# A change to a kernel

A Trainium2 kernel in raw Bass. Each change is traced through the code before it is run; then its result is given, and at the end why.

## The inputs

From the reference program:

~~~python
kernel_name = 'mk_gnn_resnorm_d2_gnn_r64_b9f274'
~~~

The reference program's inputs, by name, type and shape:

~~~text
x: float32 [100000, 128]
src: int32 [25000]
dst: int32 [25000]
edge_attr_3: float32 [25000, 3]
L0_gnn_W1: float32 [128, 131]
L0_gnn_b1: float32 [128]
L0_gnn_W2: float32 [128, 256]
L1_gnn_Wq: float32 [3, 128, 128]
L1_gnn_bq: float32 [3, 128]
L1_gnn_Wk: float32 [3, 128, 128]
L1_gnn_bk: float32 [3, 128]
L1_gnn_Wv: float32 [3, 128, 128]
L1_gnn_bv: float32 [3, 128]
L1_gnn_Ws: float32 [3, 128, 128]
L1_gnn_bs: float32 [3, 128]
~~~

## The kernel

This version passes the check below. Parts that the changes do not touch are left out, as marked.

~~~python
import numpy as np
import concourse.bass as bass
from concourse import mybir
from concourse.alu_op_type import AluOpType as ALU
from contextlib import ExitStack
FP32 = mybir.dt.float32
BF16 = mybir.dt.bfloat16
I32 = mybir.dt.int32
U8 = mybir.dt.uint8
ACT = mybir.ActivationFunctionType
N_NODES, N_EDGES, D = 100000, 25000, 128
P = 128
J = 4
T = P * J
NT = -(-N_EDGES // T)
NC = NT * J
NS = NC * P
HC = NC // 2
LAYERS = 3
DENSE_TILES = -(-N_NODES // T)
UNROLL = 4
FIRST = -UNROLL
SPLIT = 96
SKIP_AT = LAYERS * (D + 1)
LAST_AT = SKIP_AT + LAYERS * D
# ... lines 26 to 31 stand in the diff
EPS = 1e-5
SKIP = 1.0e6
def iterations_end(last):
# ... lines 35 to 43 stand in the diff
SRC_NODES = -2
DST_NODES = SRC_NODES + node_count(SRC_FIRST, SRC_LAST, src_nodes)
# ... lines 46 to 49 left out
GC = J * max(GROUPS)
MASKS = 7
LAG = max(GROUPS) + 9
LAYER_END = [NT + LAG + 4] * (LAYERS - 1) + [NT + 10]
# ... lines 54 to 63 stand in the diff
    g = [g for g in range(NG) if i == GROUP_FIRST[g + 1] - 1 + phase]
    return g[0] if g else None
def gnn_program(nc, x, xsrc_idx, xdst_idx, slot_ids, dst_pad, wT, w1a, w1b, w2a, w2b,
                wqT, wkT, bq, wv, bv, ws, bs, bs_col, which_part, out):
    ctx = ExitStack()
    with ctx:
        def sb(name, shape, dt=FP32):
            return ctx.enter_context(nc.sbuf_tensor(name, shape, dt))
        def pb(name, shape=(P, 512), dt=FP32):
            return ctx.enter_context(nc.psum_tensor(name, list(shape), dt))
        def sem(name):
            return ctx.enter_context(nc.semaphore(name))
# ... lines 76 to 84 stand in the diff
        lanes_d = nc.dram_tensor("lanes_d", (NC, MASKS * P), FP32).ap()
        link_d = nc.dram_tensor("link_d", (3, 2 * NC), FP32).ap()
        cross_d = nc.dram_tensor("cross_d", (1, 2 * NC), FP32).ap()
# ... lines 88 to 104 left out
        logit_c = sb("logit_c", [P, NC])
        alpha_c = sb("alpha_c", [P, NC])
# ... lines 107 to 115 left out
        ob = sb("ob", [P, 2, J, D])
        stat = sb("stat", [P, 2, J, 6])
        mv = sb("mv", [P, 2, 2, J, 2])
# ... lines 119 to 126 stand in the diff
        sel = sb("sel", [P, 2, J, P])
        zcol = sb("zcol", [P, 1])
# ... lines 129 to 132 left out
        va, vb, vc, vd = (scratch[0:HC, n * 2 * P:(n + 1) * 2 * P].rearrange("c (k e) -> c k e", k=2) for n in range(4))
        fixrest = scratch[0:HC, 0:2 * (D + 1)].rearrange("c (k f) -> c k f", k=2)
        fixparts = scratch.bitcast(BF16)[0:HC, 4 * (D + 1):(4 + 2 * FIX) * (D + 1)].rearrange("c (n k f) -> c n k f", n=FIX, k=2)
        lastcols, change = (g1T.rearrange("p a n -> p (a n)")[:, n * NC:(n + 1) * NC] for n in range(2))
        shared = ctx.enter_context(ExitStack())
        def phase(name, shape, dt=FP32):
# ... lines 139 to 147 stand in the diff
        bseg = sb("bseg", [P, 4, J, 2, P], U8)
# ... lines 149 to 153 left out
        lane_f, lane_m, lane_e, lane_z, lane_a = (sb(f"lane_{n}", [P, P]) for n in "fmeza")
        links = sb("links", [1, 3, 2 * GC + 2])
        row_link, row_reset, row_once = (links[:, n, :] for n in range(3))
        row_mz = sb("row_mz", [1, 2, 2 * GC + 1])
# ... lines 158 to 165 left out
        last = phase("last", h)
        linkc = phase("linkc", [HC, 2, 3, 2])
        crossc = phase("crossc", [HC, 2, 2])
        di, dp, dn = phase("di", h, I32), phase("dp", h, I32), phase("dn", h, I32)
# ... lines 170 to 183 left out
        scat_all = logit_c.bitcast(I32)
        dst_last = sb("dst_last", [1, NT], I32)
        need = sb("need", [1, 2, NT])
# ... lines 187 to 195 stand in the diff
        o_out = [sem(f"o_out{k}") for k in range(2)]
# ... lines 197 to 199 left out
        act_root, act_out = sem("act_root"), sem("act_out")
# ... lines 201 to 242 stand in the diff
                on = [0 <= i - s < NT for s in range(-8, 20)]
                if not nodes(i):
                    step(i, i % UNROLL, lambda s: on[s + 8], (0, 0, lambda s: False))
# ... lines 246 to 249 left out
        def settle(eng):
            eng.sem_inc(s_passed, 1)
# ... lines 252 to 254 left out
        def count(base, t, k=1):
            return t * k + (base + k)
        def slot_count(base, t, u, ring, by=16):
            return (t - u) * (by // ring) + (base + by)
        def node_slots(ring, u):
            return 16 * len(range(u, DENSE_TILES, ring))
        def in_slot(ring, u, phases, by=16):
            return by * phases * len(range(u, NT, ring))
# ... lines 263 to 281 left out
        def node_pe(pe, i, u, on, y_bank=1):
# ... lines 283 to 409 left out
        def node_zy(dve, i, u, on, y_bank=1):
# ... lines 411 to 480 left out
        def edge_minus_mean(dve, s, k, i, u, on, chain, at):
# ... lines 482 to 485 left out
            elif on(s):
# ... lines 487 to 506 stand in the diff
        t_e, t_v = ([sem(f"T_{w}{n}") for n in range(m)] for w, m in (("pe", 4), ("dve", 3)))
        act_eT = sem("act_eT")
        ag_in = [sem(f"ag_in{k}") for k in range(4)]
        ah_out = [sem(f"ah_out{k}") for k in range(4)]
        a_e, a_v = sem("A_pe"), sem("A_dve")
        b_e, b_v = ([sem(f"B_{w}{n}") for n in range(m)] for w, m in (("pe", 3), ("dve", 3)))
        relu_ready = sem("relu_ready")
        bi_in = [sem(f"bi_in{k}") for k in range(4)]
# ... lines 515 to 521 stand in the diff
        terms_clear = sem("terms_clear")
# ... lines 523 to 529 left out
        def wait_all(eng, pairs):
            for s, n in pairs:
# ... lines 532 to 540 stand in the diff
                return done
            return (done + [(e1_out[k], in_slot(2, k, l + 2)) for k in range(2)]
                    + [(b_v[1], 4 * NT * (l + 1)), (relu_ready, NT * (l + 1))])
        def layer_steps(l, step):
            n = LAYER_NODES[l]
            for i in range(FIRST, LAYER_END[l]):
# ... lines 547 to 549 left out
                else:
                    seen = [0 <= n - s < DENSE_TILES for s in range(-8, 20)]
                    step(i, lambda s: on[s + 8], (n, n % UNROLL, lambda s: seen[s + 8]))
                    n += 1
        def out_steps(step):
# ... lines 555 to 561 stand in the diff
                    step(i, i % UNROLL, lambda s: on[s + 8], (n, n % UNROLL, lambda s: seen[s + 8]))
                    n += 1
            assert n >= DENSE_TILES + 10
# ... lines 565 to 604 left out
        def _(sp):
            for a, b in ((wqT_s, wqT), (wkT_s, wkT)):
                sp.dma_start(a[:, :, :], b).then_inc(s_w, 16)
            sp.dma_start(bq_s[:, :], bq).then_inc(s_w, 16)
            sp.dma_start(bias_raw[:, SKIP_AT:LAST_AT], bass.AP(bs.tensor, 0, [[0, SPLIT], [1, LAYERS * D]])).then_inc(s_b, 16)
            sp.dma_start(bias_rest[:, 0:LAYERS * D], bass.AP(bv.tensor, 0, [[0, SPLIT], [1, LAYERS * D]])).then_inc(s_b, 16)
# ... lines 611 to 616 stand in the diff
                node_load(sp, *node)
                if i == SRC_FIRST:
                    sp.dma_start(bvcol_s[:, :], bv.rearrange("l d -> d l"), allow_slow_non_contiguous=True).then_inc(s_seg, 16)
# ... lines 620 to 624 left out
                    sp.dma_start(dst_last[:, :], bass.AP(dst_pad.tensor, T, [[0, 1], [T, NT]]),
                                 allow_slow_non_contiguous=True).then_inc(need_in, 16)
# ... lines 627 to 636 stand in the diff
                if i == 2:
                    sp.wait_ge(scat_ready, 1)
                    sp.dma_start(scat_d.rearrange("t p j -> p t j"),
                                 idx_all[:, :].rearrange("p (t j) -> p t j", j=J)).then_inc(s_scout, 16)
# ... lines 641 to 645 left out
                if i == 10 and on(0):
                    for n in range(3):
# ... lines 648 to 660 stand in the diff
                        sp.wait_ge(s_e[1], count(0, t - 2))
                        settle(sp)
# ... lines 663 to 665 left out
                    for n in range(3):
                        sp.dma_start(wt[n * 3 * ATTRS:(n + 1) * 3 * ATTRS, k, :], attr_d[:, bass.ds(t * T, T)]).then_inc(
# ... lines 668 to 678 left out
                if on(6):
# ... lines 680 to 685 left out
                    sp.dma_start(edge_rows(U[2], t, NS), r2[:, k]).then_inc(S_out[3][k], 16)
                node_store(sp, *node)
            edge_node_steps(src_step, SRC_FIRST, SRC_LAST, SRC_NODES, src_nodes)
            wait_all(sp, src_end)
            sp.dma_start(cross2_b[:, :, :].rearrange("p c k -> p (c k)"), cross_d.broadcast_to([P, 2 * NC])).then_inc(cross_in, 16)
            def dst_step(i, u, on, node):
                node_load(sp, *node)
# ... lines 693 to 705 stand in the diff
                if on(-1):
                    t, k = i + 1, (u + 1) % 4
                    if not isinstance(t, int) or t >= 4:
# ... lines 709 to 742 stand in the diff
                             ).then_inc(s_fixbias, 16)
                def layer_step(i, on, node, l=l):
                    b0, fused = l * NT, l < LAYERS - 1
                    node_load(sp, *node)
                    if i == FIRST + 2:
                        sp.wait_ge(s_fixd, 2 * (l + 1))
                        for n in range(FIX):
                            sp.dma_start(bass.AP(fix_d[l].tensor, n * NC * (D + 1), [[D + 1, HC], [HC * (D + 1), 2], [1, D + 1]]),
# ... lines 751 to 762 stand in the diff
                            sp.wait_ge(a_e, count(b0, t - 2))
                        sp.dma_start(ends[FIX:2 * FIX, k, :], tail_d[:, t * T:(t + 1) * T].broadcast_to([FIX, T])).then_inc(
# ... lines 765 to 767 left out
                    if on(2):
                        t, k = i - 2, (i - 2) % 4
                        sp.wait_ge(ag_in[k], slot_count(in_slot(4, k, l, 64), t, k, 4, 64))
# ... lines 771 to 819 left out
        def _(gp):
            gp.memset(ident[:, :], 0.0).then_inc(s_id, 1)
            gp.wait_ge(s_id, 1)
            gp.affine_select(out=ident[:, :], in_=ident[:, :], compare_op=ALU.not_equal, fill=1.0, base=0,
                             pattern=[[-1, P]], channel_multiplier=1).then_inc(s_id, 1)
            gp.memset(one[:, :], 1.0).then_inc(s_id, 1)
# ... lines 826 to 881 stand in the diff
            for t in range(NT):
# ... lines 883 to 887 left out
                for j in range(J):
                    gp.indirect_dma_start(out, bass.IndirectOffsetOnAxis(scat_all[:, t * J + j:t * J + j + 1], 0),
                                          hT[:, t * T + j * P:t * T + (j + 1) * P], None, bounds_check=N_NODES - 1,
                                          oob_is_err=False).then_inc(s_fin[t % 2], 16)
            wait_all(gp, [(s_fin[k], in_slot(2, k, 1, 64)) for k in range(2)])
        @block.tensor
        def _(pe):
# ... lines 895 to 903 left out
            def src_step(i, u, on, node):
# ... lines 905 to 978 left out
            def dst_step(i, u, on, node):
                if on(7):
                    t, k = i - 7, (u - 7) % 2
                    pe.wait_ge(edge_ready, count(0, t))
                    if on(8):
                        pe.wait_ge(act_hT, count(0, t - 1))
                    for j in range(J):
                        mm = nc.tensor.transpose(bank[7][:, j * P:(j + 1) * P], e1[:, k, j, :], ident[:, :])
# ... lines 987 to 993 stand in the diff
                        mm = nc.tensor.transpose(bank[3][:, j * P:(j + 1) * P], er[:, k4, j, 0:D], ident[:, :])
                    mm.then_inc(t_e[0], 1)
                node_pe(pe, *node)
                if on(1):
                    t, k, k4 = i - 1, (u - 1) % 2, (u - 1) % 4
                    pe.wait_ge(rows_in[k4], slot_count(0, t, k4, 4))
                    pe.wait_ge(t_v[0], count(0, t))
                    if on(3):
                        pe.wait_ge(t_v[1], count(0, t - 2, 4))
                    for j in range(J):
                        mm = nc.tensor.matmul(bank[4 + 2 * k][:, j * P:(j + 1) * P], rr[:, k4, j, :], sel[:, k, j, :],
                                              start=True, stop=True)
                    mm.then_inc(t_e[1], 1)
                if on(3):
                    t, k = i - 3, (u - 3) % 2
                    pe.wait_ge(act_eT, count(0, t))
                    pe.wait_ge(t_v[1], count(0, t, 4))
                    if on(4):
                        pe.wait_ge(t_v[2], (t - 1) * 5 + 1)
                    for j in range(J):
                        c = slice(j * P, (j + 1) * P)
                        nc.tensor.matmul(bank[5][:, c], eT[:, k, c], w2a_s[:, :], start=True, stop=False)
                        mm = nc.tensor.matmul(bank[5][:, c], g1T[:, k, c], w2b_s[:, :], start=False, stop=True)
                    mm.then_inc(t_e[2], 1)
# ... lines 1018 to 1111 left out
            def out_step(i, u, on, node):
                l = LAYERS - 1
                b0 = l * NT
                if on(1):
                    t, k, k4 = i - 1, (i - 1) % 2, (i - 1) % 4
# ... lines 1117 to 1141 left out
        def _(act):
            def edge_out(k, y, rows):
                for j in range(J):
                    op = nc.scalar.activation(rows[:, j, :], y[:, j, :], ACT.Identity,
                                              scale=eri[:, k, j:j + 1], bias=ebias[:, k, j:j + 1])
                op.then_inc(edge_ready, 1)
            def scale_rows(rows, t):
                for j in range(J):
# ... lines 1150 to 1155 stand in the diff
                if i == -2:
                    act.wait_ge(parts_ready, 1)
                    for n in range(3):
# ... lines 1159 to 1165 stand in the diff
                        act.wait_ge(s_e[2], count(0, i - 2))
# ... lines 1167 to 1169 left out
                if on(2):
                    act.wait_ge(s_v[0], (i - 1) * 5)
# ... lines 1172 to 1190 left out
                if on(5):
                    t, k = i - 5, (u - 5) % 2
                    act.wait_ge(s_e[5], count(0, t))
                    if on(7):
                        act.wait_ge(S_out[2][k], slot_count(0, t - 2, k, 2))
                    nc.scalar.activation(r1[:, k], chunk_rows(bank[3][:, :]), ACT.Copy).then_inc(s_a[4], 1)
                    act.wait_ge(s_e[6], count(0, t))
# ... lines 1198 to 1203 stand in the diff
                if on(2):
                    t, k = i - 2, u % 2
                    act.wait_ge(t_e[0], count(0, t))
                    if on(4):
                        act.wait_ge(t_e[2], count(0, t - 2))
                    nc.scalar.activation(eT[:, k, :], bank[3][:, :], ACT.Copy).then_inc(act_eT, 1)
                node_x(act, *node)
                if on(5):
                    act.wait_ge(t_v[2], (i - 4) * 5)
                    root(emv[:, (u - 5) % 2, :, 1], ers[:, :], edge_root)
                node_act(act, *node)
                if on(6):
                    t, k = i - 6, u % 2
                    act.wait_ge(t_v[2], (i - 5) * 5 + 4)
                    if on(8):
                        act.wait_ge(e1_out[k], slot_count(0, t - 2, k, 2))
                        act.wait_ge(t_e[3], count(0, t - 2))
                    edge_out(k, ey[:, (u - 6) % 4], e1[:, k])
                if on(7):
# ... lines 1223 to 1228 stand in the diff
                b0 = l * NT
                def layer_step(i, on, node, l=l, b0=b0):
                    fused = l < LAYERS - 1
                    if fused and on(LAG + 3):
                        t, k = i - LAG - 3, (i - LAG - 3) % 2
                        act.wait_ge(b_e[2], count(b0, t))
                        act.wait_ge(e1_out[k], slot_count(in_slot(2, k, l + 1), t - 2, k, 2) if t >= 2 else in_slot(2, k, l + 1))
# ... lines 1236 to 1246 left out
                    if fused and on(LAG + 1):
                        t = i - LAG - 1
                        act.wait_ge(b_e[1], count(b0, t))
                        nc.scalar.activation(hT[:, t * T:(t + 1) * T], row_bank(t)[:, :], ACT.Relu,
                                             bias=bsv_s[:, l:l + 1]).then_inc(relu_ready, 1)
# ... lines 1252 to 1260 left out
            def out_step(i, u, on, node):
                b0 = (LAYERS - 1) * NT
                if on(0):
                    t, k4 = i, i % 4
# ... lines 1265 to 1277 left out
        def _(dve):
            steps = [0]
            def link(op):
                steps[0] += 1
                op.then_inc(s_vl, 1)
                dve.wait_ge(s_vl, steps[0])
# ... lines 1284 to 1313 left out
            def segment_order():
# ... lines 1315 to 1327 left out
                link(nc.vector.scalar_tensor_tensor(vd[:, :, :], notlast, SKIP, di[:, :, :], ALU.mult, ALU.add))
                nc.vector.tensor_tensor(bsv_s[:, :], bscol_s[:, :], bvcol_s[:, :], ALU.add).then_inc(ord_ready, 1)
            def scatter_index():
# ... lines 1331 to 1336 stand in the diff
                link(nc.vector.tensor_tensor(attr_rest, attr_raw, attr_parts[:, 0], ALU.subtract))
                link(nc.vector.tensor_copy(attr_parts[:, 1], attr_rest))
                link(nc.vector.tensor_tensor(attr_raw, attr_rest, attr_parts[:, 1], ALU.subtract))
# ... lines 1340 to 1356 left out
            def link_rows():
                link(nc.vector.tensor_copy(linkc[:, :, 0, 0:1], notstart[:, :, 0:1]))
                link(nc.vector.tensor_tensor(linkc[:, :, 0, 1:2], vb[:, :, P - 1:P], va[:, :, 0:1], ALU.is_equal))
                link(nc.vector.tensor_scalar(linkc[:, :, 1, :], linkc[:, :, 0, :], -1.0, BIG, ALU.add, ALU.mult))
                link(nc.vector.memset(linkc[:, :, 2, 0:1], 1.0))
# ... lines 1362 to 1371 stand in the diff
                if i == SRC_FIRST + 2:
                    segment_order()
                if i == SRC_FIRST + 4:
                    scatter_index()
# ... lines 1376 to 1381 stand in the diff
                    link_rows()
                node_zy(dve, *node)
                if on(1):
                    after(dve, chain, at - 1)
                    dve.wait_ge(s_e[2], count(0, i - 1))
                    nc.vector.scalar_tensor_tensor(ey[:, (u - 1) % 2], chunk_rows(bank[5][:, :]), 0.0,
                                                   er[:, (u - 1) % 4, :, 0:D], ALU.max, ALU.add).then_inc(chain, 1)
                elif on(2):
                    passed(dve, chain, at)
                node_inv(dve, *node)
                edge_inv(dve, 1, 1, i, u, on, chain, at, 0)
                node_sums(dve, *node)
                edge_sums(dve, 1, 1, i, u, on, chain, at, ey[:, (u - 1) % 2])
                node_norm(dve, *node)
                if on(2):
                    t, k = i - 2, u % 2
                    dve.wait_ge(chain, at + 2)
                    if on(4):
                        dve.wait_ge(S_out[1][k], slot_count(0, t - 2, k, 2))
                        dve.wait_ge(s_e[3], count(0, t - 2))
                    for j in range(J):
                        op = nc.vector.tensor_scalar(e1[:, k, j, :], ey[:, k, j, :], emv[:, k, j, 0:1], eri[:, k, j:j + 1],
                                                     ALU.subtract, ALU.mult)
                    op.then_inc(chain, 1)
                elif on(1):
# ... lines 1407 to 1412 stand in the diff
                chain, at = t_v[2], (i - 4) * 5
# ... lines 1414 to 1416 left out
                if on(0):
                    dve.wait_ge(seg_in[u % 4], slot_count(0, i, u % 4, 4))
# ... lines 1419 to 1442 left out
                node_norm(dve, *node)
# ... lines 1444 to 1457 stand in the diff
            link(nc.vector.memset(ends[:, :, :], 0.0))
# ... lines 1459 to 1464 stand in the diff
                b0 = l * NT
# ... lines 1466 to 1647 left out
        "xsrc_idx": tiles(_np.concatenate([src, fill])),
        "xdst_idx": tiles(_np.concatenate([dst, fill])),
# ... lines 1650 to 1677 left out
~~~

## The check

Each version is built for the chip and then run in the instruction-level simulator with its race detector on. The run must end, and the outputs must be finite and agree with the reference within bounds. A version can fail by a data race, a semaphore race, a deadlock, NaN or inf, wrong values, a read of memory that it has not written, or a refusal by the build. The simulator fills memory that was never written with NaN and refuses most reads of bytes that still belong to an earlier tile.

## Change 1, to the kernel above

~~~diff
--- before.py
+++ after.py
@@ -26,6 +26,8 @@
 MID_AT = LAST_AT + D
 NBIAS = MID_AT + D
 ATTRS = 4
+PAIR = 2
+RANK_RING = 3
 TERMS = 9 * ATTRS
 ROWS = 96
 BIG = 1.0e30
@@ -35,9 +37,9 @@
     return NT + last + 1
 SRC_LAST, DST_LAST, A_LAST, B_LAST = 6, 7, 4, 6
 def src_nodes(i):
-    return 0 if 0 <= i < NT and i % 4 == 3 else 1
+    return 1
 def dst_nodes(i):
-    return 2 if 0 <= i < NT and i % 4 == 1 else 1
+    return 1
 def node_count(first, last, nodes):
     return sum(nodes(i) for i in range(first, iterations_end(last)))
 SRC_FIRST = -7
@@ -54,10 +56,11 @@
 def layer_nodes(l):
     if l < LAYERS - 1:
         return list(range(FIRST, 10))
-    return [i for i in range(FIRST, LAYER_END[l]) if i < 0 or i % 3 != 2]
+    return [i for i in range(FIRST, NT - 2) if i < 0 or i % 3 != 2]
 LAYER_NODES = [DST_NODES + node_count(FIRST, DST_LAST, dst_nodes) + sum(len(layer_nodes(k)) for k in range(l)) for l in range(LAYERS)]
 OUT_NODES = LAYER_NODES[-1] + len(layer_nodes(LAYERS - 1))
 LATE = OUT_NODES - 9
+OUT_STEPS_AT = [i for i in range(4, NT + B_LAST) if i % 2 == 0]
 def node_row(t):
     return t * T if not isinstance(t, int) else min(t * T, N_NODES - T)
 def group_of(i, phase):
@@ -76,9 +79,8 @@
         U = [nc.dram_tensor(f"u{l}", (2 * NS, D), FP32).ap() for l in range(LAYERS)]
         msg_d = nc.dram_tensor("msg_d", (NS, D), FP32).ap()
         hs_d = nc.dram_tensor("hs_d", (NS, D), FP32).ap()
-        map_d = nc.dram_tensor("map_d", (N_NODES, 1), FP32).ap()
-        found_d = nc.dram_tensor("found_d", (NT, P, J), FP32).ap()
-        srcslot_d = nc.dram_tensor("srcslot_d", (NT, P, J), I32).ap()
+        table_d = nc.dram_tensor("table_d", (NC + 1, P), FP32).ap()
+        firsts_d = nc.dram_tensor("firsts_d", (1, NC), I32).ap()
         scat_d = nc.dram_tensor("scat_d", (NT, P, J), I32).ap()
         attr_d = nc.dram_tensor("attr_d", (3 * ATTRS, NS), BF16).ap()
         seg_d = nc.dram_tensor("seg_d", (NC, 2 * P), U8).ap()
@@ -119,8 +121,7 @@
         rs, ri = sb("rs", [P, 2, J]), sb("ri", [P, 4, 2, J])
         fbias = sb("fbias", [P, 4, J])
         eps_s = sb("eps_s", [P, 1])
-        gi = sb("gi", [P, 4, J], I32)
-        gm = sb("gm", [P, 4, J], I32)
+        slot_rows = sb("slot_rows", [P, NC], I32)
         er = sb("er", [P, 4, J, D + 1])
         e1 = sb("e1", [P, 2, J, D])
         g1T = sb("g1T", [P, 2, T])
@@ -139,9 +140,18 @@
             return shared.enter_context(nc.sbuf_tensor(name, shape, dt))
         ey = phase("ey", [P, 4, J, D])
         seg = phase("seg", [P, 4, J, 2, P], U8)
-        found = phase("found", [P, 2, J])
         idx_all = phase("idx_all", [P, NC], I32)
         slot_all = phase("slot_all", [P, NC])
+        src_all, dst_all = phase("src_all", [P, NC], I32), phase("dst_all", [P, NC], I32)
+        src_f = phase("src_f", [P, NC])
+        chunk_first = phase("chunk_first", [P, NC])
+        chunk_i = phase("chunk_i", [P, NC], I32)
+        chunk_n = phase("chunk_n", [P, 4, PAIR])
+        within = phase("within", [P, NC])
+        place = phase("place", [P, P])
+        found_rows = phase("found_rows", [P, RANK_RING, PAIR, P])
+        compared = phase("compared", [P, PAIR, NC], BF16)
+        matched = phase("matched", [P, PAIR, P], BF16)
         shared.close()
         ends = sb("ends", [ROWS, 2, T], BF16)
         fixes = sb("fixes", [ROWS, 2, J * (D + 1)], BF16)
@@ -187,9 +197,13 @@
         need_i = sb("need_i", [1, 2, NT], I32)
         def final_rows(t):
             return hT[:, t * T:(t + 1) * T].rearrange("p (j f) -> p j f", j=J)
-        minus = ob.rearrange("p a j f -> p (a j f)")[:, 0:800]
+        minus = ob.rearrange("p a j f -> p (a j f)")[:, 0:P]
         bank = [pb(f"bank{k}") for k in range(8)]
-        s_w, s_b, s_seg, s_mapset, s_id = (sem(n) for n in ("s_w", "s_b", "s_seg", "s_mapset", "s_id"))
+        s_w, s_b, s_seg, s_table, s_id = (sem(n) for n in ("s_w", "s_b", "s_seg", "s_table", "s_id"))
+        s_src, s_dst, s_firsts = sem("s_src"), sem("s_dst"), sem("s_firsts")
+        firsts_ready, chunk_counted, chunk_ready, rank_read, slot_ready = (
+            sem(n) for n in ("firsts_ready", "chunk_counted", "chunk_ready", "rank_read", "slot_ready"))
+        rank_in = [sem(f"rank_in{k}") for k in range(RANK_RING)]
         s_wn, s_slots = sem("s_wn"), sem("s_slots")
         skip_in = [sem(f"skip_in{k}") for k in range(4)]
         x_in = [sem(f"x_in{k}") for k in range(4)]
@@ -201,42 +215,6 @@
         NODE_STEPS, OUT_STEPS = 6, 4
         Z_STEP, Y_STEP, X1_STEP = 1, 2, 5
         block = ctx.enter_context(nc.Block())
-        def pipeline(eng, step, last, nodes_from=None, every=1, nodes_until=None, back=10, flat=False):
-            end, block = iterations_end(last), UNROLL * every
-            def node_at(i):
-                if nodes_from is None or i % every or (nodes_until is not None and i >= nodes_until):
-                    return None
-                return nodes_from + (i - FIRST) // every
-            def stages(i):
-                edge = [0 <= i - s < NT for s in range(-2, back + 1)]
-                n = node_at(i - i % every)
-                return edge + [n is not None and 0 <= n - s < DENSE_TILES for s in range(-3, 11)]
-            def run(i, known, turn=0):
-                n = node_at(known)
-                if n is None:
-                    node = (0, 0, lambda s: False)
-                else:
-                    node = (turn * UNROLL + n, n % UNROLL, lambda s: 0 <= n - s < DENSE_TILES)
-                step(i, known % UNROLL, lambda s: 0 <= known - s < NT, node)
-            if flat:
-                for k in range(FIRST, end):
-                    run(k, k)
-                return
-            i = FIRST
-            while i < end:
-                blocks = 0
-                while i + block * (blocks + 1) <= end and all(
-                        stages(k) == stages(i) for k in range(i + block * blocks, i + block * (blocks + 1))):
-                    blocks += 1
-                if blocks > 1:
-                    with eng.Fori(0, blocks) as r:
-                        for k in range(i, i + block):
-                            run(r * block + k, k, r)
-                    i += block * blocks
-                else:
-                    for k in range(i, min(i + UNROLL, end)):
-                        run(k, k)
-                    i += UNROLL
         def edge_node_steps(step, first, last, nodes_from, nodes):
             n = nodes_from
             for i in range(first, iterations_end(last)):
@@ -487,20 +465,16 @@
                 passed(dve, chain, at + k + 2)
         def edge_rows(a, t, base=0):
             return a[bass.ds(t * T + base, T), :].rearrange("(j p) f -> p j f", p=P)
-        i_in = [sem(f"i_in{k}") for k in range(4)]
         seg_in = [sem(f"seg_in{k}") for k in range(4)]
         hr_in = [sem(f"hr_in{k}") for k in range(3)]
         fix_in = [sem(f"fix_in{k}") for k in range(2)]
         s_cols, s_fixd, s_fixout, s_fixbias, s_segout = (sem(n) for n in ("s_cols", "s_fixd", "s_fixout", "s_fixbias", "s_segout"))
         act_hT, b_rows, b_z, b_scaled = sem("act_hT"), sem("b_rows"), sem("b_z"), sem("b_scaled")
         need_in, need_ready = sem("need_in"), sem("need_ready")
-        m_out = [sem(f"m_out{k}") for k in range(4)]
         g_in = [sem(f"g_in{k}") for k in range(4)]
-        f_out = [sem(f"f_out{k}") for k in range(2)]
         w_in = [sem(f"w_in{k}") for k in range(2)]
         S_out = [[sem(f"S_out{n}{k}") for k in range(2)] for n in range(4)]
         s_e, s_a, s_v = ([sem(f"S_{w}{n}") for n in range(m)] for w, m in (("pe", 7), ("act", 6), ("dve", 1)))
-        gi_in = [sem(f"gi_in{k}") for k in range(4)]
         tg_in = [sem(f"tg_in{k}") for k in range(4)]
         rows_in = [sem(f"rows_in{k}") for k in range(4)]
         e1_out = [sem(f"e1_out{k}") for k in range(2)]
@@ -515,7 +489,7 @@
         soft_pe, soft_act, soft_dve, lanes_in = (sem(n) for n in ("soft_pe", "soft_act", "soft_dve", "lanes_in"))
         masks_ready, cross_in, s_lanes = sem("masks_ready"), sem("cross_in"), sem("s_lanes")
         consts_ready, ord_ready, scat_ready, s_scout = (sem(n) for n in ("consts_ready", "ord_ready", "scat_ready", "s_scout"))
-        s_fd, s_fc, s_fo, s_wt = (sem(n) for n in ("s_fd", "s_fc", "s_fo", "s_wt"))
+        s_wt = sem("s_wt")
         s_fin = [sem(f"s_fin{k}") for k in range(2)]
         s_vl = sem("s_vl")
         s_passed = sem("s_passed")
@@ -532,9 +506,8 @@
                 eng.wait_ge(s, n)
         node_end = [(o_out[k], node_slots(2, k)) for k in range(2)]
         src_end = ([(q[k], in_slot(2, k, 1)) for q in S_out for k in range(2)]
-                   + [(m_out[k], in_slot(4, k, 1, 64)) for k in range(4)]
                    + [(s_lanes, 176), (s_scout, 16), (s_segout, 48)])
-        dst_end = [(q[k], in_slot(2, k, 1)) for q in (e1_out, f_out) for k in range(2)] + [(act_hT, NT)]
+        dst_end = [(q[k], in_slot(2, k, 1)) for q in (e1_out,) for k in range(2)] + [(act_hT, NT)]
         def layer_end(l):
             done = [(ah_out[k], in_slot(4, k, l + 1)) for k in range(4)] + [(a_v, NT * (l + 1)), (soft_dve, 6 * NG * (l + 1))]
             if l == LAYERS - 1:
@@ -555,7 +528,7 @@
             n = OUT_NODES
             for i in range(-2, NT + B_LAST + 1):
                 on = [0 <= i - s < NT for s in range(-8, 20)]
-                if i % 2 or n >= DENSE_TILES + 10:
+                if i not in OUT_STEPS_AT or n >= DENSE_TILES + 10:
                     step(i, i % UNROLL, lambda s: on[s + 8], (0, 0, lambda s: False))
                 else:
                     seen = [0 <= n - s < DENSE_TILES for s in range(-8, 20)]
@@ -611,6 +584,7 @@
             sp.dma_start(ws_s[:, :, :], ws).then_inc(s_wn, 16)
             sp.dma_start(w2a_s[:, :], w2a).then_inc(s_wn, 16)
             sp.dma_start(bscol_s[:, :], bs_col).then_inc(s_wn, 16)
+            sp.dma_start(src_all[:, :].rearrange("p (t j) -> p t j", j=J), xsrc_idx.rearrange("t p j -> p t j")).then_inc(s_src, 16)
             for a, shift in ((dp, 0), (di, 1), (dn, 2)):
                 sp.dma_start(a[:, :, :], chunk_major(shift)).then_inc(s_seg, 16)
             def src_step(i, u, on, node):
@@ -627,10 +601,20 @@
                 if i == SRC_FIRST + 1:
                     sp.dma_start(slot_all[:, :].rearrange("p (t j) -> p t j", j=J),
                                  slot_ids.rearrange("t p j -> p t j")).then_inc(s_slots, 16)
+                    sp.dma_start(dst_all[:, :].rearrange("p (t j) -> p t j", j=J), xdst_idx.rearrange("t p j -> p t j")
+                                 ).then_inc(s_dst, 16)
                     sp.wait_ge(consts_ready, 1)
-                    sp.dma_start(map_d.rearrange("(p n) o -> p (n o)", p=125), minus[0:125, :]).then_inc(s_mapset, 16)
+                    sp.dma_start(table_d[0:1, :], minus[0:1, :]).then_inc(s_table, 16)
+                if i == SRC_FIRST + 2:
+                    sp.wait_ge(s_seg, 64)
+                    sp.dma_start(bass.AP(firsts_d.tensor, 0, [[1, HC], [HC, 2], [1, 1]]), di[:, :, 0:1],
+                                 allow_slow_non_contiguous=True).then_inc(s_firsts, 16)
+                if i == SRC_FIRST + 3:
+                    sp.wait_ge(s_firsts, 16)
+                    sp.dma_start(chunk_i[:, :], firsts_d.broadcast_to([P, NC])).then_inc(s_firsts, 16)
                 if i == SRC_FIRST + 4:
                     sp.wait_ge(ord_ready, 1)
+                    sp.dma_start(bass.AP(table_d.tensor, P, [[P, HC], [HC * P, 2], [1, P]]), vd[:, :, :]).then_inc(s_table, 16)
                     for n, b in enumerate((ordb, firstb)):
                         sp.dma_start(bass.AP(seg_d.tensor, n * P, [[2 * P, HC], [HC * 2 * P, 2], [1, P]]), b[:, :, :]).then_inc(s_segout, 16)
                     sp.dma_start(bass.AP(tail_d.tensor, 0, [[P, HC], [HC * P, 2], [1, P]]), tailb[:, :, :]).then_inc(s_segout, 16)
@@ -648,13 +632,6 @@
                         sp.dma_start(bass.AP(link_d.tensor, n * 2 * NC, [[2, HC], [2 * HC, 2], [1, 2]]), linkc[:, :, n, :]
                                      ).then_inc(s_lanes, 16)
                     sp.dma_start(bass.AP(cross_d.tensor, 0, [[2, HC], [2 * HC, 2], [1, 2]]), crossc[:, :, :]).then_inc(s_lanes, 16)
-                if on(-2):
-                    t, k = i + 2, (u + 2) % 4
-                    if not isinstance(t, int) or t >= 4:
-                        sp.wait_ge(g_in[k], slot_count(0, t - 4, k, 4, 64))
-                        settle(sp)
-                    sp.dma_start(gi[:, k, :], xsrc_idx[bass.ds(t, 1)].rearrange("o p j -> p (o j)")).then_inc(
-                        i_in[k], 16)
                 if on(0):
                     t, k = i, u % 2
                     if on(2):
@@ -693,13 +670,6 @@
                 if on(-2):
                     t, k = i + 2, (u + 2) % 4
                     if not isinstance(t, int) or t >= 4:
-                        sp.wait_ge(tg_in[k], slot_count(0, t - 4, k, 4, 128))
-                        settle(sp)
-                    sp.dma_start(gi[:, k, :], xdst_idx[bass.ds(t, 1)].rearrange("o p j -> p (o j)")).then_inc(
-                        gi_in[k], 16)
-                    sp.dma_start(gm[:, k, :], xsrc_idx[bass.ds(t, 1)].rearrange("o p j -> p (o j)")).then_inc(
-                        gi_in[k], 16)
-                    if not isinstance(t, int) or t >= 4:
                         sp.wait_ge(t_e[1], count(0, t - 4))
                         settle(sp)
                     sp.dma_start(rr[:, k], edge_rows(msg_d, t)).then_inc(rows_in[k], 16)
@@ -709,34 +679,15 @@
                         sp.wait_ge(t_v[1], count(0, t - 4, 4))
                         settle(sp)
                     sp.dma_start(seg[:, k], seg_rows(t)).then_inc(seg_in[k], 16)
-                if on(2):
-                    t, k, k4 = i - 2, u % 2, (u - 2) % 4
-                    sp.wait_ge(tg_in[k4], slot_count(0, t, k4, 4, 128))
-                    settle(sp)
-                    sp.dma_start(found_d[bass.ds(t, 1)].rearrange("o p j -> p (o j)"), found[:, k, :]).then_inc(
-                        f_out[k], 16)
                 if on(7):
                     t, k = i - 7, (u - 7) % 2
                     sp.wait_ge(edge_ready, count(0, t))
                     settle(sp)
                     sp.dma_start(edge_rows(U[0], t), e1[:, k]).then_inc(e1_out[k], 16)
-                if isinstance(i, int) and i == NT + 3:
-                    wait_all(sp, [(f_out[k], in_slot(2, k, 1)) for k in range(2)])
-                    sp.dma_start(logit_c[:, :].rearrange("p (t j) -> p t j", j=J),
-                                 found_d.rearrange("t p j -> p t j")).then_inc(s_fd, 16)
-                if isinstance(i, int) and i == NT + 5:
-                    sp.wait_ge(s_fc, 3)
-                    sp.dma_start(srcslot_d.rearrange("t p j -> p t j"),
-                                 idx_all[:, :].rearrange("p (t j) -> p t j", j=J)).then_inc(s_fo, 16)
                 node_store(sp, *node)
             edge_node_steps(dst_step, FIRST, DST_LAST, DST_NODES, dst_nodes)
             wait_all(sp, dst_end)
-            sp.wait_ge(s_fo, 16)
-            def slots_in(t, k):
-                sp.dma_start(gi[:, k, :], srcslot_d[bass.ds(t, 1)].rearrange("o p j -> p (o j)")).then_inc(gi_in[k], 16)
             for l in range(LAYERS):
-                slots_in(0, 0)
-                slots_in(1, 1)
                 sp.wait_ge(terms_clear, 4)
                 sp.dma_start(fixes[0:FIX].rearrange("p k (j f) -> p (k j) f", j=J),
                              biases[0:SPLIT:32, l * (D + 1):(l + 1) * (D + 1)].unsqueeze(1).broadcast_to([FIX, 2 * J, D + 1])
@@ -751,12 +702,6 @@
                                          fixparts[:, n]).then_inc(s_fixout, 16)
                     if i == 0:
                         sp.wait_ge(s_fixout, 16 * FIX * (l + 1))
-                    if on(-2):
-                        t, k = i + 2, (i + 2) % 4
-                        if t >= 4:
-                            sp.wait_ge(ag_in[k], slot_count(in_slot(4, k, l, 64), t - 4, k, 4, 64))
-                        if t >= 2:
-                            slots_in(t, k)
                     if on(0):
                         t, k = i, i % 2
                         if t >= 2:
@@ -826,56 +771,55 @@
             gp.memset(zcol[:, :], 0.0).then_inc(s_id, 1)
             gp.memset(er[:, :, :, :], 1.0).then_inc(s_id, 1)
             gp.wait_ge(s_id, 5)
-            wait_all(gp, [(s_mapset, 16), (s_slots, 16), (scat_ready, 1)])
-            def src_step(i, u, on, node):
-                if on(-1):
-                    t, k = i + 1, (u + 1) % 4
-                    gp.wait_ge(i_in[k], slot_count(0, t, k, 4))
-                    if not isinstance(t, int) or t >= 4:
-                        gp.wait_ge(s_e[0], count(0, t - 4))
-                        gp.wait_ge(s_v[0], (t - 4) * 5 + 1)
+            gp.wait_ge(s_src, 16)
+            def rank_rows(r):
+                k = r % RANK_RING
+                if r == 0:
+                    gp.wait_ge(s_table, 32)
+                gp.wait_ge(chunk_ready, r + 1)
+                if r >= RANK_RING:
+                    gp.wait_ge(rank_read, r - RANK_RING + 1)
+                settle(gp)
+                for j in range(PAIR):
+                    c = slice(PAIR * r + j, PAIR * r + j + 1)
+                    gp.indirect_dma_start(found_rows[:, k, j, :], None, table_d, bass.IndirectOffsetOnAxis(chunk_i[:, c], 0)
+                                          ).then_inc(rank_in[k], 16)
+            def edge_rows_in(t, rows, ids, done):
+                for j in range(J):
+                    gp.indirect_dma_start(er[:, t % 4, j, 0:D], None, rows,
+                                          bass.IndirectOffsetOnAxis(ids[:, t * J + j:t * J + j + 1], 0)).then_inc(done[t % 4], 16)
+            for t in range(NT):
+                if t >= 4:
+                    gp.wait_ge(s_e[0], count(0, t - 4))
+                    gp.wait_ge(s_v[0], (t - 4) * 5 + 1)
+                    settle(gp)
+                edge_rows_in(t, x, src_all, g_in)
+                if t >= 2:
+                    rank_rows(t - 2)
+            gp.wait_ge(s_dst, 16)
+            for t in range(NT):
+                if t >= 4:
+                    gp.wait_ge(t_e[0], count(0, t - 4))
+                    gp.wait_ge(t_v[2], (t - 4) * 5 + 1)
+                else:
+                    held = NT - 1 - (NT - 1 - t) % 4
+                    gp.wait_ge(s_e[0], count(0, held))
+                    gp.wait_ge(s_v[0], held * 5 + 1)
+                settle(gp)
+                edge_rows_in(t, x, dst_all, tg_in)
+                rank_rows(NT + t - 2)
+            rank_rows(2 * NT - 2)
+            rank_rows(2 * NT - 1)
+            wait_all(gp, dst_end)
+            gp.wait_ge(slot_ready, 1)
+            for l in range(LAYERS):
+                for t in range(NT):
+                    k = t % 4
+                    if t >= 4:
+                        gp.wait_ge(a_v, count(l * NT, t - 4))
+                        gp.wait_ge(ah_out[k], slot_count(in_slot(4, k, l), t - 4, k, 4))
                         settle(gp)
-                    for j in range(J):
-                        gp.indirect_dma_start(er[:, k, j, 0:D], None, x, bass.IndirectOffsetOnAxis(gi[:, k, j:j + 1], 0)
-                                              ).then_inc(g_in[k], 16)
-                    for j in range(J):
-                        c = slice(t * J + j, t * J + j + 1)
-                        gp.indirect_dma_start(map_d, bass.IndirectOffsetOnAxis(idx_all[:, c], 0), slot_all[:, c],
-                                              None, bounds_check=N_NODES - 1, oob_is_err=False).then_inc(m_out[k], 16)
-            pipeline(gp, src_step, SRC_LAST, flat=True)
-            wait_all(gp, src_end)
-            def dst_step(i, u, on, node):
-                if on(1):
-                    t, k = i - 1, (u - 1) % 4
-                    k2 = (u - 1) % 2
-                    gp.wait_ge(gi_in[k], slot_count(0, t, k, 4, 32))
-                    if not isinstance(t, int) or t >= 4:
-                        gp.wait_ge(t_e[0], count(0, t - 4))
-                        gp.wait_ge(t_v[2], (t - 4) * 5 + 1)
-                    if not isinstance(t, int) or t >= 2:
-                        gp.wait_ge(f_out[k2], slot_count(0, t - 2, k2, 2))
-                        settle(gp)
-                    for j in range(J):
-                        gp.indirect_dma_start(er[:, k, j, 0:D], None, x, bass.IndirectOffsetOnAxis(gi[:, k, j:j + 1], 0)
-                                              ).then_inc(tg_in[k], 16)
-                        gp.indirect_dma_start(found[:, k2, j:j + 1], None, map_d,
-                                              bass.IndirectOffsetOnAxis(gm[:, k, j:j + 1], 0)).then_inc(tg_in[k], 16)
-            pipeline(gp, dst_step, DST_LAST)
-            wait_all(gp, dst_end)
-            gp.wait_ge(s_fo, 16)
-            for l in range(LAYERS):
-                def a_step(i, u, on, node, l=l):
-                    if on(0):
-                        t, k = i, u % 4
-                        gp.wait_ge(gi_in[k], slot_count(in_slot(4, k, 1, 32) + in_slot(4, k, l), t, k, 4))
-                        if not isinstance(t, int) or t >= 4:
-                            gp.wait_ge(a_v, count(l * NT, t - 4))
-                            gp.wait_ge(ah_out[k], slot_count(in_slot(4, k, l), t - 4, k, 4))
-                            settle(gp)
-                        for j in range(J):
-                            gp.indirect_dma_start(er[:, k, j, 0:D], None, U[l],
-                                                  bass.IndirectOffsetOnAxis(gi[:, k, j:j + 1], 0)).then_inc(ag_in[k], 16)
-                pipeline(gp, a_step, A_LAST, back=6)
+                    edge_rows_in(t, U[l], slot_rows, ag_in)
                 wait_all(gp, layer_end(l))
             gp.wait_ge(need_ready, 1)
             gp.wait_ge(bi_in[0], 16)
@@ -987,7 +931,7 @@
                     mm.then_inc(t_e[3], 1)
                 if on(2):
                     t, k4 = i - 2, (u - 2) % 4
-                    pe.wait_ge(tg_in[k4], slot_count(0, t, k4, 4, 128))
+                    pe.wait_ge(tg_in[k4], slot_count(0, t, k4, 4, 64))
                     if on(3):
                         pe.wait_ge(act_eT, count(0, t - 1))
                     for j in range(J):
@@ -1150,6 +1094,18 @@
                     op = nc.scalar.activation(rows[:, j, 0:D], rows[:, j, 0:D], ACT.Identity,
                                               scale=alpha_c[:, t * J + j:t * J + j + 1], bias=zcol[:, 0:1])
                 op.then_inc(b_scaled, 1)
+            def chunk_counts(r):
+                if r == 0:
+                    act.wait_ge(firsts_ready, 2)
+                else:
+                    act.wait_ge(chunk_counted, r)
+                if r >= 4:
+                    act.wait_ge(chunk_ready, r - 3)
+                for j in range(PAIR):
+                    c = PAIR * r + j
+                    op = nc.scalar.activation(compared[:, j, :], chunk_first[:, :], ACT.Sign, scale=-1.0, bias=src_f[:, c:c + 1],
+                                              accum_out=chunk_n[:, r % 4, j:j + 1])
+                op.then_inc(chunk_counted, 1)
             act.wait_ge(consts_ready, 1)
             act.wait_ge(s_wn, 48)
             def src_step(i, u, on, node):
@@ -1159,7 +1115,7 @@
                         act.dma_start(attr_d[n * ATTRS:(n + 1) * ATTRS, :].rearrange("a (q n) -> (a q) n", q=P // ATTRS),
                                       attr_parts[:, n, :]).then_inc(attr_io, 16)
                 if i == 0:
-                    act.wait_ge(s_mapset, 16)
+                    act.wait_ge(s_table, 32)
                 if on(0):
                     act.wait_ge(s_e[0], count(0, i))
                     if on(2):
@@ -1198,6 +1154,8 @@
                     if on(7):
                         act.wait_ge(S_out[3][k], slot_count(0, t - 2, k, 2))
                     nc.scalar.activation(r2[:, k], chunk_rows(bank[4][:, :]), ACT.Relu).then_inc(s_a[5], 1)
+                if on(0):
+                    chunk_counts(i)
             edge_node_steps(src_step, SRC_FIRST, SRC_LAST, SRC_NODES, src_nodes)
             wait_all(act, src_end)
             def dst_step(i, u, on, node):
@@ -1223,6 +1181,8 @@
                     t = i - 7
                     act.wait_ge(t_e[3], count(0, t))
                     nc.scalar.activation(hT[:, bass.ds(t * T, T)], bank[7][:, :], ACT.Copy).then_inc(act_hT, 1)
+                if on(0):
+                    chunk_counts(NT + i)
             edge_node_steps(dst_step, FIRST, DST_LAST, DST_NODES, dst_nodes)
             wait_all(act, dst_end)
             for l in range(LAYERS):
@@ -1331,6 +1291,27 @@
                 dve.wait_ge(s_wt, 3)
                 link(nc.vector.tensor_copy(ordcol[:, :], bank[6][:, 0:NC]))
                 nc.vector.tensor_copy(idx_all[:, :], bank[7][:, 0:NC]).then_inc(scat_ready, 1)
+            def rank_constants():
+                dve.wait_ge(s_firsts, 32)
+                nc.vector.tensor_scalar(chunk_first[:, :], chunk_i[:, :], -0.5, None, ALU.add).then_inc(firsts_ready, 1)
+                dve.wait_ge(s_src, 16)
+                nc.vector.tensor_copy(src_f[:, :], src_all[:, :]).then_inc(firsts_ready, 1)
+                link(nc.vector.memset(matched[:, 0, :], 1.0))
+                link(nc.vector.tensor_tensor_scan(place[:, :], matched[:, 0, :], matched[:, 0, :], 0.0, ALU.mult, ALU.add))
+                dve.wait_ge(firsts_ready, 2)
+            def chunk_index(r):
+                dve.wait_ge(chunk_counted, r + 1)
+                nc.vector.tensor_scalar(chunk_i[:, PAIR * r:PAIR * (r + 1)], chunk_n[:, r % 4, :], 0.5, NC / 2, ALU.mult, ALU.add
+                                        ).then_inc(chunk_ready, 1)
+            def place_in_chunk(r):
+                dve.wait_ge(rank_in[r % RANK_RING], 16 * PAIR * (r // RANK_RING + 1))
+                if r:
+                    dve.wait_ge(rank_read, r)
+                for j in range(PAIR):
+                    c = PAIR * r + j
+                    op = nc.vector.scalar_tensor_tensor(matched[:, j, :], found_rows[:, r % RANK_RING, j, :], src_f[:, c:c + 1],
+                                                        place[:, :], ALU.is_equal, ALU.mult, accum_out=within[:, c:c + 1])
+                op.then_inc(rank_read, 1)
             def attr_split():
                 dve.wait_ge(attr_io, 96)
                 link(nc.vector.tensor_copy(attr_parts[:, 0], attr_raw))
@@ -1362,10 +1343,6 @@
                 link(nc.vector.tensor_scalar(linkc[:, :, 2, 1:2], linkc[:, :, 0, 1:2], -1.0, 1.0, ALU.mult, ALU.add))
                 link(nc.vector.reduce_max(crossc[:, :, 0:1], last[:, :, :], mybir.AxisListType.X))
                 link(nc.vector.tensor_scalar(crossc[:, :, 0:1], crossc[:, :, 0:1], 0.0, None, ALU.is_equal))
-                for lane in (lane_m, lane_z, lane_a):
-                    nc.vector.memset(lane[:, :], 0.0)
-                nc.vector.memset(links[:, :, :], 0.0)
-                nc.vector.memset(row_mz[:, :, :], 0.0)
                 nc.vector.tensor_copy(crossc[:, :, 1:2], notlast[:, :, P - 1:P]).then_inc(masks_ready, 1)
             def src_step(i, u, on, node):
                 chain, at = s_v[0], (i - 1) * 5
@@ -1376,6 +1353,7 @@
                     attr_split()
                 if i == SRC_FIRST + 5:
                     w1b_split()
+                    rank_constants()
                 if i == 4 and on(0):
                     lane_masks()
                 if i == 6 and on(0):
@@ -1407,6 +1385,10 @@
                     passed(dve, chain, at + 3)
                 node_means(dve, *node)
                 edge_means(dve, 1, 1, i, u, on, chain, at)
+                if on(4):
+                    place_in_chunk(i - 4)
+                if on(1):
+                    chunk_index(i - 1)
             edge_node_steps(src_step, SRC_FIRST, SRC_LAST, SRC_NODES, src_nodes)
             wait_all(dve, src_end)
             def dst_step(i, u, on, node):
@@ -1444,14 +1426,20 @@
                 edge_minus_mean(dve, 4, 1, i, u, on, chain, at)
                 node_means(dve, *node)
                 edge_means(dve, 4, 1, i, u, on, chain, at)
-                if isinstance(i, int) and i == NT + 4:
-                    dve.wait_ge(s_fd, 16)
-                    nc.vector.tensor_scalar(alpha_c[:, :], slot_all[:, :], float(NS + 1), None, ALU.add).then_inc(s_fc, 1)
-                    dve.wait_ge(s_fc, 1)
-                    nc.vector.scalar_tensor_tensor(alpha_c[:, :], logit_c[:, :], 0.0, alpha_c[:, :], ALU.is_lt, ALU.mult).then_inc(s_fc, 1)
-                    dve.wait_ge(s_fc, 2)
-                    nc.vector.tensor_tensor(idx_all[:, :], alpha_c[:, :], logit_c[:, :], ALU.add).then_inc(s_fc, 1)
-                    dve.wait_ge(s_fc, 3)
+                if on(4):
+                    place_in_chunk(NT + i - 4)
+                if on(1):
+                    chunk_index(NT + i - 1)
+                if i == NT + 4:
+                    dve.wait_ge(s_slots, 16)
+                    dve.wait_ge(rank_read, 2 * NT)
+                    dve.wait_ge(chunk_ready, 2 * NT)
+                    link(nc.vector.scalar_tensor_tensor(alpha_c[:, :], chunk_i[:, :], float(P), within[:, :], ALU.mult, ALU.add))
+                    link(nc.vector.scalar_tensor_tensor(logit_c[:, :], slot_all[:, :], float(NS + P + 1), alpha_c[:, :],
+                                                        ALU.add, ALU.subtract))
+                    link(nc.vector.scalar_tensor_tensor(logit_c[:, :], within[:, :], 0.0, logit_c[:, :], ALU.is_equal, ALU.mult))
+                    nc.vector.scalar_tensor_tensor(slot_rows[:, :], alpha_c[:, :], -float(P + 1), logit_c[:, :], ALU.add, ALU.add
+                                                   ).then_inc(slot_ready, 1)
             edge_node_steps(dst_step, FIRST, DST_LAST, DST_NODES, dst_nodes)
             wait_all(dve, dst_end)
             nc.vector.memset(fixes[:, :, :], 0.0).then_inc(terms_clear, 1)
@@ -1459,6 +1447,10 @@
             nc.vector.memset(ends[0:FIX, :, :], 1.0).then_inc(terms_clear, 1)
             dve.wait_ge(need_in, 16)
             link(nc.vector.memset(need[:, :, :], 0.0))
+            for lane in (lane_m, lane_z, lane_a):
+                nc.vector.memset(lane[:, :], 0.0)
+            nc.vector.memset(links[:, :, :], 0.0)
+            nc.vector.memset(row_mz[:, :, :], 0.0)
             dve.wait_ge(cross_in, 16)
             link(nc.vector.tensor_scalar(haslast_b[:, :], nolast_b[:, :], -1.0, 1.0, ALU.mult, ALU.add))
             for l in range(LAYERS):
~~~

### Trace

1. Hunks in order.
- Constants: `PAIR = 2`, `RANK_RING = 3`; node schedule constants; last layer's nodes stop at `NT - 2`; `OUT_STEPS_AT`.
- DRAM: `map_d`, `found_d`, `srcslot_d` go; `table_d` (NC+1 rows of 128) and `firsts_d` come.
- SBUF: `gi`, `gm`, `found` go; `slot_rows` and a set of phase tensors come; `minus` shrinks.
- Semaphores: `s_table`, `s_src`, `s_dst`, `s_firsts`, `firsts_ready`, `chunk_counted`, `chunk_ready`, `rank_read`, `slot_ready`, `rank_in[3]` replace the map ones; `pipeline` is removed.
- SP: index loads become bulk loads; table and firsts are written.
- GpSimd: flat loops, `rank_rows`, gathers through `slot_rows`.
- PE: `tg_in` count 128 becomes 64.
- ACT: `chunk_counts`. DVE: `rank_constants`, `chunk_index`, `place_in_chunk`, slot arithmetic, memsets of lanes and links moved.

2. Node counts. NT = 49, NC = 196, DENSE_TILES = 196. Source phase: range(-7, 56) is 63 nodes, so `DST_NODES` = 61. Destination: range(-4, 57) is 61, giving 122, unchanged (12 zeros and 12 twos cancelled before). Two layers of 14 give 150. Last layer: 4 + 47 - 15 = 36, so `OUT_NODES` = 186. Even i from 4 to 54 is 26 slots; 20 are needed to reach 206. `assert n >= DENSE_TILES + 10` holds exactly through the cap.

3. Mathematics of the search. Sign of `src - (first - 0.5)` summed over 196 chunks is 2c - 196; times 0.5 plus `NC / 2` gives c, the count of chunks starting at or below src. Row c of `table_d` is chunk c-1, because the table write starts at offset P, and row 0 is `minus`. The layout `[[P, HC], [HC * P, 2], [1, P]]` and the one for `firsts_d` agree: chunk = k*HC + c. Do repeated firsts across chunks break it? c picks the last such chunk, which holds the end of the segment, and `vd` lifts non-last entries by 1e6. The count is right. Only the last chunk has padding (25088 - 25000 = 88), and its first entry is real.

4. Slot arithmetic. `place` is a scan of ones, 1..128. Found: alpha = 128c + w, slot = 128(c-1) + w - 1 = alpha - 129, as `-float(P + 1)` gives. Not found: logit = slot + NS + 129 - alpha, sum slot + NS. Every value is below 2^24, so fp32 is exact. The BF16 outputs hold ±1, 0 or at most 128, and the accumulators are fp32 tensors. Operands are in SBUF with 128 partitions; GpSimd touches no PSUM.

5. Constants' writers. `s_seg` at 64: three chunk loads (48) plus `bvcol_s` at SRC_FIRST (16), which SP issues before SRC_FIRST+2. `firsts_d` is read after `s_firsts` 16; DVE waits for 32. `s_table` is waited only at 32, the full sum. `chunk_i` is later overwritten by `chunk_index(0)`: its reader increments `firsts_ready`, and ACT needs 2 before counting, so the overwrite comes after. `place` is linked before use. `src_f` is covered by `firsts_ready` 2.

6. Rings. ACT r=0 waits `firsts_ready` 2; r=4 waits `chunk_ready` 1, freeing `chunk_n` slot 0. `compared` is reused only after `chunk_counted` r. GpSimd r=3 waits `rank_read` 1, so slot 0 of `found_rows` is free, and `rank_in[0]` then aims at 64; DVE's earlier wait at 32 was already passed, so increments of two uses do not mix. DVE needs `rank_in[0]` at 32*(0+1) for r=0. Last r = 97, columns 194, 195: all 196 of `within` and `chunk_i` are filled.

7. Is there a cycle? In the source loop GpSimd at t wants `chunk_ready` t-1, made at DVE step t-1, which needs ACT step t-2 and rows up to t-1, both already issued. DVE at i wants rank i-4, which GpSimd issues at t = i-2; that in turn wants tile i-6 done. Middle trip t=20: rank 18 needs `rank_read` 16, place(15) at DVE step 19; rows 20 are already out. Crossing: destination t=0 issues rank 47, t=1 rank 48, which DVE's source step 52 needs; these do not depend on DVE leaving the source phase. At destination t=4, rank 51 wants `chunk_ready` 52, DVE step 3. Tail ranks 96 and 97 are issued before `dst_end`. No cycle appears.

8. GpSimd no longer waits `src_end`. Rows of `er` for destination t=0: held = 48 - 48%4 = 48; t=1 gives 45, t=2 gives 46, t=3 gives 47. Those are the last users of each slot, with the same PE and DVE counts as inside the loop. The gather from `U[0]` reads rows written under `S_out`; GpSimd waits `act_hT` NT, and ACT increments that only after `wait_all(act, src_end)`. The order is transitive.

9. Gathers in the layers read `slot_rows` after `slot_ready`, incremented on the last arithmetic op, whose inputs are linked. `tg_in` now counts four gathers of 16, so 64 in PE is right.

10. Overlaid memory. `ends`, `fixes`, lanes and `links` are allocated after `shared.close()`, so they may lie over the phase tensors, which grow by about 9.6 KB. Could SP write `fixes` while DVE still reads `within`? `terms_clear` 4 includes DVE increments issued after the slot block, whose phase-tensor reads are linked. The lane memsets moved past `dst_end` on DVE, where ACT's and GpSimd's accesses have been consumed. SP's first loads of `links` stand in left-out lines; by the first group's end SP has passed `a_e` waits such as `count(b0, t - 2)`, but the exact gate is not printed. Addresses of `last`, `di` and their companions also depend on left-out allocations.

11. `vd` is now also read by a DMA. Overwriting in `lane_masks` at i=4 would follow ACT's `act.wait_ge(s_table, 32)` at i=0; `w1b_split` is left out. The same ACT wait keeps `minus` from being overwritten early.

12. Weighing: no printed line yields a failure. Remaining risk is a data race on overlaid memory: moved memsets or `vd`. The riskiest new access is the `table_d` gather into `found_rows`, closed by `gp.wait_ge(rank_read, r - RANK_RING + 1)` together with `s_table` 32. The forecast is a pass.

Verdict before the run: it passes the check (chance of passing: 71 in 100).

### Result

The version passed the check. It also gave the right result on a Trainium2 chip.

## Why change 1 passed

A near version failed with a data race:

~~~text
RaceCondition: Single-core race (core 0)
WRITE(lane_m) without proper synchronization with prior op WRITE(found_rows) that updates rank_in1 to 48, but this WRITE only waited on rank_in1 >= 32. The prior op is SDMA packets on SWDGE queue 0 (qPoolDynamic) engines 0,1,2,3,4,5,6,7,8,9,10,11,12,13,14,15 (#36 on engine 0).
Prior Instruction I-4093 :  PL DMACopy out=[dt.float32@found_rows_set+256:[[768, 128], [1, 128]]] in=[dt.float32@table_d_set:[[128, 197], [1, 128]], dt.int32@chunk_i_set+8:[[196, 128], [1, 1]], R[Pool_last_index_4091]] queue=qPoolDynamic mode=Copy oob_is_err=True cce_op=AluOpType.bypass single_packet=False ant_dge_precooked=False  update:S[rank_in1]+=16
[cut]
~~~

From that version to this one:

~~~diff
--- before.py
+++ after.py
@@ -1344,8 +1344,4 @@
                 link(nc.vector.reduce_max(crossc[:, :, 0:1], last[:, :, :], mybir.AxisListType.X))
                 link(nc.vector.tensor_scalar(crossc[:, :, 0:1], crossc[:, :, 0:1], 0.0, None, ALU.is_equal))
-                for lane in (lane_m, lane_z, lane_a):
-                    nc.vector.memset(lane[:, :], 0.0)
-                nc.vector.memset(links[:, :, :], 0.0)
-                nc.vector.memset(row_mz[:, :, :], 0.0)
                 nc.vector.tensor_copy(crossc[:, :, 1:2], notlast[:, :, P - 1:P]).then_inc(masks_ready, 1)
             def src_step(i, u, on, node):
@@ -1452,4 +1448,8 @@
             dve.wait_ge(need_in, 16)
             link(nc.vector.memset(need[:, :, :], 0.0))
+            for lane in (lane_m, lane_z, lane_a):
+                nc.vector.memset(lane[:, :], 0.0)
+            nc.vector.memset(links[:, :, :], 0.0)
+            nc.vector.memset(row_mz[:, :, :], 0.0)
             dve.wait_ge(cross_in, 16)
             link(nc.vector.tensor_scalar(haslast_b[:, :], nolast_b[:, :], -1.0, 1.0, ALU.mult, ALU.add))
~~~

The easiest place to break is memory shared by two lifetimes. `found_rows` is a phase tensor released by `shared.close()`, and the near version's message shows `lane_m` lying over it.

There the memsets stood in `link_rows()`, run at `if i == 6 and on(0):`. By then DVE had done `place_in_chunk(1)` at step 5, waiting `rank_in1 >= 32` and raising `rank_read` to 2. That is just what `gp.wait_ge(rank_read, r - RANK_RING + 1)` needs for r = 4, whose slot is 4 % 3 = 1. The message names that gather: `found_rows_set+256` is slot 1, `chunk_i_set+8` is column 8, and the count goes to 48. Nothing ordered it before the memset.

In this version the memsets follow `wait_all(dve, dst_end)`. Before that, at step NT + 3, DVE has run `place_in_chunk(97)`, and `dve.wait_ge(rank_in[r % RANK_RING], 16 * PAIR * (r // RANK_RING + 1))` has been met for every rank 0 to 97. No gather into `found_rows` remains in flight.

The ring wait protects one slot against its next gather, not the whole tensor against an overlay. The message supplies the deciding rule: the write must be ordered after the gather's completion, here by a wait for its full count. The DMA skill page agrees that only the full count means the data landed.

The trace in hindsight. The forecast was right. Step 10 decided it: it saw that lanes and `links` may lie over the phase tensors and that the memsets moved past `dst_end`. It closed with "ACT's and GpSimd's accesses have been consumed", true, but quoted no `rank_in` wait. Step 12 did name the moved memsets as a remaining overlay risk, but it called the gather into `found_rows` the riskiest new access and took the ring wait as closing it, whereas the near run broke on that gather against the overlay.

The recount gives 61, 122, 150, 186 and 26 slots for 20; held tiles 48, 45, 46, 47; and 9,584 bytes net growth.

Step 10's gate for SP's `links` loads and step 11's `w1b_split` rested on left-out lines. The simulator pass raises no fault there for this build. Step 11's `vd` order is closed by printed lines: ACT counts only after `s_table` 32, and `chunk_index(0)` waits `chunk_counted`.

To carry over. When a change adds tensors to a region that later tensors reuse, find the first write of each later tensor, early memsets included, and check that it is ordered after every access to the old tensor, by engines and by DMAs; for the DMAs into it, as for the gathers here, a wait for their full counts gives that, by its engine itself or through a signal that another engine gave after such a wait. A ring wait for one slot does not give that.
